# A change to a kernel

A Trainium2 kernel in raw Bass. Each change is traced through the code before it is run; then its result is given, and at the end why.

## The inputs

The reference program's inputs, by name, type and shape:

~~~text
x: float32 [32, 128, 128]
ctx_1024: float32 [32, 77, 128]
L0_xattn_Wq: float32 [128, 128]
L0_xattn_bq: float32 [128]
L0_xattn_Wk: float32 [128, 128]
L0_xattn_bk: float32 [128]
L0_xattn_Wv: float32 [128, 128]
L0_xattn_bv: float32 [128]
L0_xattn_Wo: float32 [128, 128]
L0_xattn_bo: float32 [128]
L0_ffn_Wg: float32 [8, 128]
L0_ffn_W1: float32 [8, 256, 128]
L0_ffn_b1: float32 [8, 256]
L0_ffn_W2: float32 [8, 256, 128]
L0_ffn_b2: float32 [8, 256]
L0_ffn_W3: float32 [8, 128, 256]
L0_ffn_b3: float32 [8, 128]
L1_xattn_Wq: float32 [128, 128]
L1_xattn_bq: float32 [128]
L1_xattn_Wk: float32 [128, 128]
L1_xattn_bk: float32 [128]
L1_xattn_Wv: float32 [128, 128]
L1_xattn_bv: float32 [128]
L1_xattn_Wp: float32 [128, 128]
L1_xattn_bp: float32 [128]
L1_ffn_rW: float32 [128, 8]
L1_ffn_rb: float32 [8]
L1_ffn_W1: float32 [8, 128, 512]
L1_ffn_b1: float32 [8, 512]
L1_ffn_W2: float32 [8, 512, 128]
L1_ffn_b2: float32 [8, 128]
L1_ffn_sW1: float32 [2, 128, 512]
L1_ffn_sb1: float32 [2, 512]
L1_ffn_sW2: float32 [2, 512, 128]
L1_ffn_sb2: float32 [2, 128]
~~~

## The kernel

This version passes the check below. Parts that the changes do not touch are left out, as marked.

~~~python
import numpy as np
import concourse.bass as bass
from concourse import mybir
from contextlib import ExitStack
F32 = mybir.dt.float32
F32R = mybir.dt.float32r
BF16 = mybir.dt.bfloat16
F16 = mybir.dt.float16
I32 = mybir.dt.int32
ALU = mybir.AluOpType
ACT = mybir.ActivationFunctionType
AX = mybir.AxisListType
P = 128
NT = 32
NK = 77
H = 16
DH = P // H
HG = 4
# ... lines 19 to 23 left out
BLK = 256
NBIG, NSMALL = 31, 9
NB = NBIG + NSMALL
F0, F1 = 256, 512
UP = 512
NC0, NC1 = F0 // P, F1 // P
B0 = UP + F0
B1 = UP + F1
W0C = B0 + 2 * NC0 + P
# ... lines 33 to 41 stand in the diff
NTOK = NT * P
PITCH = NTOK + P
DSMALL, DBIG = 7, 3
SPARE = DSMALL * P + DBIG * BLK
NSLOT = 32
GT = 4
NGRP = NT // GT
# ... lines 49 to 52 left out
SPAN = HALF * NK
NCK = -(-SPAN // P)
# ... lines 55 to 77 left out
def constants():
# ... lines 79 to 91 left out
    c[:, K_LE:K_INDEX] = np.concatenate([BLK * le, P * le])
    i = np.arange(NSLOT)
    c[:, K_INDEX:K_SPARE] = np.concatenate([BLK * (i - NBIG), P * (i - NSMALL)])
    spare = E * PITCH + DSMALL * P
    c[:, K_SPARE:K_DONE] = np.repeat([spare + DBIG * BLK, spare], NSLOT)
    c[:, K_DONE:K_BASE] = [stored(l * NB + NSTILL + (k - NSTILL) % NYB) for l in range(2) for k in range(NYB)]
# ... lines 98 to 106 left out
def tiles_of(u):
    return 2 if ORDER[u % NB][0] == "b" else 1
def column_of(u):
    kind, i = ORDER[u % NB]
    return i if kind == "b" else NSLOT + i
def may_be_spare(u):
    kind, i = ORDER[u % NB]
    return i < (DBIG if kind == "b" else DSMALL)
def stored(u):
    return 16 * sum(tiles_of(w) for w in range(u % NYB, u, NYB))
def chunk_of(b):
    return b % 3 + 2 * (b // 3)
def value_pieces():
    out = []
    for h in range(HALF):
        for c in range(NCK):
            f0, f1 = max(h * NK, c * P), min((h + 1) * NK, (c + 1) * P)
            if f0 < f1:
                b = 3 * (h // HG) + c - 2 * (h // HG)
                out.append((h, f0 - h * NK, f1 - h * NK, f0 - c * P, b * 32 + h % HG * DH))
# ... lines 127 to 130 left out
U_LAST = NGRP - 1
SETS = ((0, 3), (3, 5), (5, NGRP))
def spread_constants():
    c = np.zeros((P, D_N), np.float32)
    k, f = np.arange(P), np.arange(P)
    for t in range(GT):
        for b in range(6):
            for r in range(P):
                h = (P * chunk_of(b) + r) // NK
# ... lines 140 to 142 left out
        src = 32 * (f // 32) + HG * t + f % 32 // DH
        c[:, D_X + t * P:D_X + (t + 1) * P] = k[:, None] == src[None, :]
    return c
def after(eng, sem, count):
    if isinstance(count, int) and count <= 0:
        return
    eng.wait_ge(sem, count)
def live(n):
    return 0 <= n < NGRP
# ... lines 152 to 163 left out
def build(nc, a, out):
    ctx = ExitStack()
    with ctx:
        sems = {}
        def S(name):
            if name not in sems:
                sems[name] = ctx.enter_context(nc.semaphore(name))
            return sems[name]
        def sb(name, shape, dt=F32):
            return ctx.enter_context(nc.sbuf_tensor(name, shape, dt))
# ... lines 174 to 181 stand in the diff
        wa = sb("wa", [P, W_N])
        wq0, wk0, wv0, wo0 = (wa[:, i:i + P] for i in (W_Q0, W_K0, W_V0, W_O0))
        wq1, wk1, wv1, wp1 = (wa[:, i:i + P] for i in (W_Q1, W_K1, W_V1, W_P1))
        wr = [wa[:, i:i + E] for i in (W_R0, W_R1)]
        qk_col = wa[:, 0:4]
        bias = sb("bias", [P, 6, P])
        rb = sb("rb", [P, E])
        tri = sb("tri", [P, P], BF16)
        pairm = sb("pairm", [P, P], BF16)
        same = sb("same", [P, P], BF16)
        ones_b = sb("ones_b", [P, 1], BF16)
        ones_row = sb("ones_row", [1, P])
        ident = cst[:, K_ID:K_TRI]
# ... lines 195 to 206 stand in the diff
        top = sb("top", [P, TOPK, CT])
        first = sb("first", [P, TOPK, CT])
        high_ = [sb(f"high{i}", [P, CT], I32) for i in range(2)]
        oh = sb("oh", [P, NT, TOPK, E], BF16)
        delta = [sb(f"delta{i}", [P, CT]) for i in range(2)]
# ... lines 212 to 234 left out
        e_i = sb("e_i", [1, 3, 2 * NSLOT], I32)
        erow = sb("erow", [1, 3, 2 * NSLOT])
        mark = sb("mark", [1, 1])
        low_i = sb("low_i", [1, len(SETS) * NYB], I32)
        low = sb("low", [1, len(SETS) * NYB])
# ... lines 240 to 249 stand in the diff
        cxk = wide + hS
        yS = [sb(f"yS{i}", [P, GT * P]) for i in range(2)]
        ctx_all = xeT_all[:, 0:NT * NK]
        dcst = xeT_all[:, NT * NK:NT * NK + D_N]
        pT = [[w[:] for w in ws] for ws in (wide, hS)]
        kblk = [[b[i][:].rearrange("p c n -> p (c n)")[:, k * HG * NK:(k + 1) * HG * NK]
                 for b, k in ((hT, 0), (hT, 1), (hT, 2), (hg, 0))] for i in range(2)]
        qT4 = yS
        xn0, xnT0, oT0, xeT0 = lent[0][:, 0:512], lent[0][:, 512:1024], lent[1][:, 0:512], lent[1][:, 512:1024]
        xn4, xnT4 = (hT[0][:, 2 * i:2 * i + 2, :].rearrange("p c n -> p (c n)") for i in range(2))
        oT4 = hT[1][:, 0:2, :].rearrange("p c n -> p (c n)")
# ... lines 261 to 270 left out
        table = sb("table", [1, 1])
        pairs = [ctx.enter_context(nc.psum_tensor(f"pair{i}", [P, 1024], F32)) for i in range(4)]
        bank = [p[:, i * 512:(i + 1) * 512] for p in pairs for i in range(2)]
        nums = pairs[1][:].rearrange("p (t c) -> p t c", t=GT)
        xs_dram = [nc.dram_tensor(f"xs_sorted{l}", (E * PITCH + SPARE, ROW), F32).ap() for l in range(2)]
        y_dram = [nc.dram_tensor(f"y_tok{l}", (TOPK * NTOK + E * P + SPARE, P), F32).ap() for l in range(2)]
        block = ctx.enter_context(nc.Block())
        def vm(u, t):
            at = (GT * (u % 2) + t) * VB
            return w_all[:, at:at + VB]
        def vm_count(n):
            return 16 * (NVP * n - NVA) if n > 0 else 0
        def value_stage(u):
            at = V_STAGE + u % 2 * GT * P
            return w_all[0:NK, at:at + GT * P]
        def kvm(g):
            return kvm_all[:, g * GT * KVC:(g + 1) * GT * KVC].rearrange("p (t c) -> p t c", t=GT)
        def unit_columns(n):
            return (3, NCK - 3)[n % 2] * P
# ... lines 290 to 292 left out
            return 5 if u == U_LAST else 6
        def kept_bank(u):
            return 5 if u == U_LAST else 6
        def logit_bank(u):
# ... lines 297 to 302 stand in the diff
        def _(sp):
            def inputs(t0, t1, name):
                sp.dma_start(x_sb[:, t0:t1, :], a["x"][t0:t1].rearrange("b s d -> s b d")).then_inc(S(name), 16)
            def row(i, n, name):
                sp.dma_start(bias[:, i, :], a[n].partition_broadcast(P)).then_inc(S(name), 16)
            def contexts(t0, t1, name):
                sp.dma_start(ctx_all[:, t0 * NK:t1 * NK].rearrange("d (t k) -> d t k", k=NK),
                             a["ctxT"][t0:t1].rearrange("t d k -> d t k")).then_inc(S(name), 16)
            for k in range(NEARLY):
                inputs(k * GT, (k + 1) * GT, f"x_in{k}")
                contexts(k * GT, (k + 1) * GT, f"ctx_in{k}")
            sp.dma_start(dcst, a["dcst"]).then_inc(S("dcst_in"), 16)
            def values(u):
# ... lines 316 to 318 left out
                blocks = w_all[:, at:at + GT * VB].rearrange("p (x c) -> p x c", c=VB // 2)
# ... lines 320 to 325 left out
            inputs(NEARLY * GT, NT, f"x_in{NEARLY}")
# ... lines 327 to 331 left out
            for l in range(2):
                for k in range(0, SPARE, BLK):
                    n = min(BLK, SPARE - k)
                    sp.dma_start(xs_dram[l][E * PITCH + k:E * PITCH + k + n, :], a["pads"][E * P + k:E * P + k + n, :])\
                        .then_inc(S("blocks_padded"), 16)
            for u in range(1, NGRP):
                values(u)
            def routed(l):
                wsrc = a[f"w{l}"]
                wc = (W0C, W1C)[l]
                def block_weights(u):
                    after(sp, S("y_sum"), u - NWB + 1)
                    b = column_of(u)
                    e = sp.value_load(e_i[0:1, 0, b:b + 1], min_val=0, max_val=E - 1)
                    sp.dma_start(w_blk[u % NWB][:, 0:wc], wsrc[bass.ds(e, 1)].rearrange("o p c -> p (o c)"))\
                        .then_inc(S(f"w_in{u % NWB}"), 16)
                def block_rows(u):
                    after(sp, S(f"y_out{u % NYB}"), stored(u - NXR + NYB))
                    b, n = column_of(u), tiles_of(u)
                    r = sp.value_load(e_i[0:1, 1, b:b + 1], min_val=0, max_val=E * PITCH + SPARE - n * P)
                    if u < first_real:
                        count = sp.value_load(e_i[0:1, 2, b:b + 1], min_val=1, max_val=3)
                        sp.wait_ge(S("sorted"), count)
# ... lines 355 to 361 stand in the diff
                u0, u1 = l * NB, (l + 1) * NB
                first_real = next(u for u in range(u0, u1) if not may_be_spare(u))
                sp.wait_ge(S("tails"), l + 1)
                for k in range(0, E - 3):
                    tail_rows(k)
                sp.wait_ge(S("emap"), l + 1)
                sp.wait_ge(S("blocks_padded"), 16 * 2 * -(-SPARE // BLK))
                for k in range(AHEAD):
                    if k < NWB:
                        block_weights(u0 + k)
                    block_rows(u0 + k)
                for u in range(u0, u1):
                    if u + NWB < u1:
                        block_weights(u + NWB)
                    if u + AHEAD < u1:
                        block_rows(u + AHEAD)
# ... lines 378 to 382 left out
                results(l, 0, "low_in", range(NGRP))
                for i, (g0, g1) in enumerate(SETS):
                    for k in range(NYB):
                        if g1 < NGRP:
                            sp.wait_ge(S(f"y_out{k}"), landed[(i + 1) * NYB + k])
                        else:
                            sp.wait_ge(S(f"y_out{k}"), stored(u1 + k))
# ... lines 390 to 398 left out
            sp.wait_ge(S("stored"), 16 * NGRP)
        @block.gpsimd
        def _(pool):
# ... lines 402 to 404 left out
            g.memset(ones_row[:], 1.0).then_inc(S("pool_const"), 1)
            g.memset(mark[:], 0.0).then_inc(S("sorted"), 1)
            g.memset(w_all[:, 0:2 * GT * VB], 0.0).then_inc(S("pool_const"), 1)
            for i in range(2):
                g.memset(sm[i][:, SPAN:NCK * P], 0.0).then_inc(S("pool_const"), 1)
# ... lines 410 to 417 left out
            def inverse_std(l, w, name, u):
                pool.wait_ge(S(f"{name}_var"), NGRP * l + u + 1)
                if name == "ln" and l == 0:
                    after(pool, S("xn_ready0"), u)
                link(g.tensor_scalar(ve4[w][:], mv4[w][:, :, 1], EPS, None, ALU.add))
                link(g.tensor_tensor(rstd4[w][:], ve4[w][:], half4[:], ALU.pow))
                link(g.tensor_tensor(nmr4[w][:], mv4[w][:, :, 0], rstd4[w][:], ALU.mult))
                g.tensor_scalar(nmr4[w][:], nmr4[w][:], -1.0, None, ALU.mult).then_inc(S(f"{name}_norm"), 1)
            def gate_exp(l, c):
# ... lines 427 to 432 left out
                for i, op in ((0, ALU.add), (1, ALU.subtract)):
# ... lines 434 to 442 left out
            def attention0():
                def residual_bias(u):
# ... lines 445 to 447 left out
                    g.tensor_tensor(xg, xg, bias[:, 0, :].unsqueeze(1).to_broadcast([P, GT, P]), ALU.add)\
                        .then_inc(S("x_bias0"), 1)
                def keys(u):
                    pool.wait_ge(S("kf_ready"), u + 1)
                    after(pool, S("s_done"), 2 * GT * (u - 1))
                    for t in range(GT):
                        last = g.tensor_tensor(kblk[u % 2][t].rearrange("p (h k) -> p h k", h=HG),
                                               kf4[:, t * NK:(t + 1) * NK].unsqueeze(1).to_broadcast([P, HG, NK]),
                                               cst[:, K_H4:K_REV].unsqueeze(2).to_broadcast([P, HG, NK]), ALU.mult)
                    last.then_inc(S("kblk_ready"), 1)
                for v in range(-1, NGRP):
# ... lines 459 to 490 left out
            def attention1():
                for u in range(-2, NGRP + 2):
# ... lines 493 to 501 left out
            def results(l):
                for u in range(l * NB, (l + 1) * NB):
                    pool.wait_ge(S("y_ready"), u + 1)
                    for t in range(tiles_of(u)):
                        g.indirect_dma_start(y_dram[l], bass.IndirectOffsetOnAxis(
                            ap=xr[u % NXR][:, t, P:P + 1].bitcast(I32), axis=0), ysb[u % NYB][:, t, :], None)\
# ... lines 508 to 519 left out
        def _(act):
            s_ = nc.scalar
            def first_row(i, n):
                act.dma_start(bias[:, i, :], a[n].partition_broadcast(P)).then_inc(S("bias_in0"), 16)
            act.dma_start(wa[:, 0:W_HEAD], a["wa"][:, 0:W_HEAD]).then_inc(S("head_in"), 16)
            act.dma_start(cst[:], a["cst"]).then_inc(S("cst_in"), 16)
            act.dma_start(wa[:, W_HEAD:W_N], a["wa"][:, W_HEAD:W_N]).then_inc(S("wa_in"), 16)
# ... lines 527 to 533 stand in the diff
            def normed(w, t, dst, src):
                return s_.activation(dst, src, ACT.Identity, bias=nmr4[w][:, t:t + 1], scale=rstd4[w][:, t:t + 1])
            def keep_input(l, u):
                act.wait_ge(S("lne_norm"), NGRP * l + u + 1)
                for t in range(GT):
# ... lines 539 to 541 left out
            def norm_input(l, u, dst):
                act.wait_ge(S("ln_norm"), NGRP * l + u + 1)
# ... lines 544 to 550 left out
            def context_values(g):
                act.wait_ge(S("cx_vals"), g + 1)
                copy_out(kvm(g)[0:NK, :, 0:P], bank[2 + g % 2][0:NK, :].rearrange("k (t d) -> k t d", t=GT))\
                    .then_inc(S("cx_v"), 1)
            def context_exp(g):
                act.wait_ge(S("cx_sub"), g + 1)
                s_.activation(cxk[g][0:NK, :], cxk[g][0:NK, :], ACT.Exp).then_inc(S("cx_exp"), 1)
            def attention0():
                def exps(T, gs):
                    for gr in gs:
# ... lines 561 to 565 left out
                        s_.activation(pT[T % 2][gr][:, 0:n], bank[2 + gr % 2][:, 0:n], ACT.Exp, scale=SCALE)\
# ... lines 567 to 573 left out
                def expanded(u):
                    act.wait_ge(S("rdx_done"), u + 1)
                    copy_out(rdx[:], bank[rdx_bank(u)][:]).then_inc(S("rdx_ready"), 1)
                def key_features(u):
                    act.wait_ge(S("k_done"), u + 1)
                    after(act, S("kblk_ready"), u)
                    s_.activation(kf4[:], bank[7][:, 0:GT * NK], ACT.Identity, bias=qk_col[:, 1:2])\
                        .then_inc(S("kf_ready"), 1)
                def values_kept(u):
# ... lines 583 to 586 left out
                    copy_out(value_stage(u), bank[7 if u else 5][0:NK, :]).then_inc(S("v_kept"), 1)
                def queries(u):
                    act.wait_ge(S("q_done0"), u + 1)
                    after(act, S("s_done"), 2 * GT * (u - 1))
                    s_.activation(qT4[u % 2][:], bank[7][:], ACT.Identity, bias=qk_col[:, 0:1])\
                        .then_inc(S("qT_ready"), 1)
                def first_values():
                    act.wait_ge(S("v_kept"), 1)
                    blocks = w_all[:, 0:GT * VB].rearrange("p (x c) -> p x c", c=VB // 2)
# ... lines 596 to 635 left out
                for g in range(1, NGRP):
                    context_exp(g)
                    if live(g + 3):
                        context_values(g + 3)
            def routed(l):
# ... lines 641 to 656 stand in the diff
                    up(u)
            attention0()
            routed(0)
            def attention1():
                def gelu(u, k):
                    i = (16 * (u - 1) - 8 + k) // 2
                    if 0 <= i < NC1S * NGRP:
# ... lines 664 to 666 left out
                        s_.activation(hS[i % 4][:], bank[4 + i % 2][:], ACT.Gelu, bias=w_sh[:, col:col + 1])\
# ... lines 668 to 671 left out
                def shared_out(u):
# ... lines 673 to 676 left out
                    s_.activation(yS[u % 2][:], bank[6][:], ACT.Identity, bias=sb2[:], scale=1.0 / NSH)\
                        .then_inc(S("sy_ready"), 1)
                for u in range(-1, NGRP + 2):
# ... lines 680 to 685 left out
                    if u == NGRP + 1:
                        tail_rows(1, 5)
                    if live(u):
                        act.wait_ge(S("f_sub"), u + 1)
                        s_.activation(e4, qb4, ACT.Exp).then_inc(S("f_exp"), 1)
# ... lines 691 to 693 left out
                    if u == NGRP + 1:
# ... lines 695 to 698 left out
                    if u == NGRP + 1:
# ... lines 700 to 712 left out
            for g in range(NGRP):
# ... lines 714 to 717 left out
        def _(dve):
# ... lines 719 to 724 left out
            def choose(l, c, k):
# ... lines 726 to 729 left out
                if k == 0:
                    after(dve, S("delta"), NCH * l + c)
                    src = lg[:, ts, :]
                else:
                    src = lg2[:]
                    link(v.scalar_tensor_tensor(src, oh[:, ts, 0, :], -BIG, lg[:, ts, :], ALU.mult, ALU.add))
                link(v.reduce_max(top[:, k, :], src, AX.X))
                link(v.tensor_tensor(eqs[:], src, over_e(top[:, k, :]), ALU.is_equal))
                link(v.tensor_tensor(eqs[:], eqs[:], rev, ALU.mult))
                link(v.reduce_max(first[:, k, :], eqs[:], AX.X))
                link(v.tensor_tensor(oh[:, ts, k, :], rev, over_e(first[:, k, :]), ALU.is_equal))
                if k == 1:
# ... lines 742 to 744 left out
                    v.tensor_scalar(high_[c % 2][:], top[:, 0, :], float(NTOK), None, ALU.mult).then_inc(S("delta"), 1)
# ... lines 746 to 749 left out
            def gates(l, c):
# ... lines 751 to 755 left out
                link(v.tensor_scalar(wsum[:, 0:ct], ex, 1.0, None, ALU.add))
                link(v.reciprocal(gate[0][:, ts], wsum[:, 0:ct]))
                link(v.tensor_tensor(gate[1][:, ts], ex, gate[0][:, ts], ALU.mult))
            def slots(l, c):
# ... lines 760 to 766 left out
                link(v.tensor_tensor(posn[:, 0:n, :], rank_bank(l)[:, 0:n * E].rearrange("p (c e) -> p c e", e=E),
                                     cst[:, K_BASE:K_N].unsqueeze(1).to_broadcast([P, n, E]), ALU.add))
                link(v.tensor_tensor(posn[:, 0:n, :], posn[:, 0:n, :], oh[:, ts, :, :].rearrange("p t c e -> p (t c) e"),
                                     ALU.mult))
                link(v.reduce_sum(slot[:, 0:n], posn[:, 0:n, :], AX.X))
                v.tensor_copy(slot_i[:, c * n:(c + 1) * n], slot[:, 0:n]).then_inc(S("slots"), 1)
            def region_tails(l):
                dve.wait_ge(S("counts"), l + 1)
                link(v.tensor_tensor(tail[:], bank[4 - l][0:1, 0:E], cst[0:1, K_BASE:K_N], ALU.add))
                v.tensor_copy(tail_i[:], tail[:]).then_inc(S("tails"), 1)
            def block_list(l):
                link(v.tensor_scalar(cnt[:], bank[4 - l][0:1, 0:E], float(P - 1), None, ALU.add))
# ... lines 779 to 782 left out
                link(v.scalar_tensor_tensor(til[:, 1, :], til[:, 0, :], -2.0, til[:, 1, :], ALU.mult, ALU.add))
                link(v.tensor_tensor(upto[:], til[:].unsqueeze(2).to_broadcast([1, 2, E, E]),
                                     cst[0:1, K_LE:K_INDEX].rearrange("p (k a b) -> p k a b", k=2, a=E), ALU.mult))
                link(v.reduce_sum(cum[:], upto[:], AX.X))
                link(v.tensor_scalar(excess[:], cum[:, 0, E - 1:E], float(-NBIG * BLK), 0.0, ALU.add, ALU.max))
                link(v.tensor_tensor(split[:], cum[:, 0, :], excess[:].to_broadcast([1, E]), ALU.min))
                link(v.tensor_tensor(edge[:, 0, 1:E + 1], cum[:, 0, :], split[:], ALU.subtract))
                link(v.tensor_tensor(edge[:, 1, 1:E + 1], cum[:, 1, :], split[:], ALU.add))
                def over_slots(ap):
                    return ap.unsqueeze(2).to_broadcast([1, 2, NSLOT, E])
                link(v.tensor_tensor(index[:], cst[0:1, K_INDEX:K_SPARE].rearrange("p (k i) -> p k i", k=2),
                                     edge[:, :, E:E + 1].to_broadcast([1, 2, NSLOT]), ALU.add))
# ... lines 795 to 797 left out
                link(v.tensor_scalar(erow[:, 0, :], erow[:, 0, :], -1.0, 0.0, ALU.add, ALU.max))
                link(v.tensor_scalar(erow[:, 2, :].rearrange("p (k i) -> p k i", k=2), inside[:, :, :, 0], float(l + 1), 1.0,
                                     ALU.mult, ALU.add))
# ... lines 801 to 803 left out
                link(v.tensor_tensor(base[:, 1, :], base[:, 1, :], whole[:], ALU.add))
                link(v.tensor_tensor(inside[:], inside[:], over_slots(base[:]), ALU.mult))
                link(v.reduce_max(spare[:], inside[:], AX.X))
                row = erow[:, 1, :].rearrange("p (k i) -> p k i", k=2)
                link(v.scalar_tensor_tensor(row, index[:], 0.0, cst[0:1, K_SPARE:K_DONE].rearrange("p (k i) -> p k i", k=2),
                                            ALU.is_lt, ALU.mult))
                link(v.tensor_tensor(row, row, index[:], ALU.add))
                link(v.tensor_tensor(row, row, spare[:], ALU.add))
                v.tensor_copy(e_i[:], erow[:]).then_inc(S("emap"), 1)
            def low_counts(l):
                n = len(SETS)
                link(v.tensor_tensor(until[:], pre[:], edge[:, 0, E - 1:E].to_broadcast([1, n]), ALU.add))
                link(v.tensor_tensor(below[:, :, NSTILL:NB], index[:, 0, ISTILL:NBIG].unsqueeze(1)
                                     .to_broadcast([1, n, NB - NSTILL]),
                                     until[:].unsqueeze(2).to_broadcast([1, n, NB - NSTILL]), ALU.is_lt))
# ... lines 819 to 821 left out
                link(v.scalar_tensor_tensor(low[:].rearrange("p (i k) -> p i k", i=n),
                                            low[:].rearrange("p (i k) -> p i k", i=n), float(2 * 16), done, ALU.mult, ALU.add))
                v.tensor_copy(low_i[:], low[:]).then_inc(S("low_set"), 1)
            def routed(l):
                bcol = B0 + NC0
# ... lines 827 to 841 stand in the diff
                def outputs(u):
                    n = tiles_of(u)
# ... lines 844 to 850 stand in the diff
                    v.tensor_tensor(y, y, xr[u % NXR][:, 0:n, P + 1:P + 2].to_broadcast([P, n, P]), ALU.mult)\
# ... lines 852 to 864 stand in the diff
                        low_counts(l)
            def shared_add(g):
                dve.wait_ge(S("sT_done"), g + 1)
                xg = x_sb[:, GT * g:GT * (g + 1), :].rearrange("p t d -> p (t d)")
                v.tensor_tensor(xg, xg, bank[7][:], ALU.add).then_inc(S("sx_added"), 1)
            def combine(l, g, c, done):
                dve.wait_ge(S(("low_in", "high_in")[c] + str(g)), 16 * (l + 1))
                xg = x_sb[:, GT * g:GT * (g + 1), :]
                v.tensor_tensor(xg, xg, xa[:, GT * g:GT * (g + 1), c, 0:P], ALU.add).then_inc(S(done), 1)
# ... lines 874 to 884 left out
            def context_shift(g):
                k = heads(bank[g % 2][0:NK, :])
                dve.wait_ge(S("cx_keys"), g + 1)
                after(dve, S("cx_sub"), g)
                link(v.reduce_max(cxm[0:NK, 0, :], k, AX.X))
                v.tensor_tensor(heads(cxk[g][0:NK, :]), k, cxm[0:NK, 0, :].unsqueeze(2).to_broadcast([NK, GT * H, DH]),
                                ALU.subtract).then_inc(S("cx_sub"), 1)
            def context_soft(g, step):
                cx = heads(cxk[g][0:NK, :])
                if step == 0:
                    dve.wait_ge(S("cx_exp"), g + 1)
                    after(dve, S("cx_soft"), g)
                    link(v.reduce_sum(cxm[0:NK, 1, :], cx, AX.X))
                if step == 1:
                    link(v.reciprocal(cxm[0:NK, 2, :], cxm[0:NK, 1, :]))
                if step == 2:
                    v.tensor_tensor(cx, cx, cxm[0:NK, 2, :].unsqueeze(2).to_broadcast([NK, GT * H, DH]), ALU.mult)\
                        .then_inc(S("cx_soft"), 1)
            def context_kept(g):
# ... lines 904 to 907 left out
                v.tensor_tensor(kv[:, :, :, 0:P], got[:, :, :, 0:P],
                                cst[:, K_BD:K_H16].unsqueeze(1).unsqueeze(1).to_broadcast([P, 2, 2, P]), ALU.mult)
                v.tensor_tensor(kv[:, :, :, P:P + H],
                                cst[:, K_H16:K_H4].unsqueeze(1).unsqueeze(1).to_broadcast([P, 2, 2, H]),
                                got[:, :, :, P:P + 1].to_broadcast([P, 2, 2, H]), ALU.mult).then_inc(S("kvm_ready"), 1)
            def attention0():
                def score(ab):
                    return pairs[0][:].rearrange("q (b c) -> q b c", b=2)[:, :, 0:HG * NK]\
# ... lines 916 to 919 left out
                def score_sub(T, ab):
                    after(dve, S("t_done"), NG * (T - 1) + 2 * ab + 2)
                    v.tensor_tensor(sm[ab][:, 0:SPAN].rearrange("q (b h k) -> q b h k", b=2, k=NK), score(ab),
                                    smax[ab][:].rearrange("q (b h) -> q b h", b=2).unsqueeze(3)
                                    .to_broadcast([P, 2, HG, NK]), ALU.subtract).then_inc(S("s_sub"), 1)
                def tiles(u):
                    return x_sb[:, GT * u:GT * (u + 1), :]
                def inverse_sums(u):
                    dve.wait_ge(S("pvd_done"), GT * (u + 1))
                    v.reciprocal(rden[:], bank[5][:, 0:P]).then_inc(S("rden"), 1)
# ... lines 930 to 934 left out
                def output(u):
                    dve.wait_ge(S("rdx_ready"), u + 1)
                    dve.wait_ge(S("pvn_done"), GT * (u + 1))
                    v.tensor_tensor(oT0, bank[4][:], rdx[:], ALU.mult).then_inc(S("o_ready0"), 1)
                def residual(u):
                    dve.wait_ge(S("proj_done0"), u + 1)
                    dve.wait_ge(S("x_bias0"), u + 1)
                    v.tensor_tensor(tiles(u), tiles(u), bank[proj_bank(u)][:].rearrange("p (t d) -> p t d", t=GT), ALU.add)\
# ... lines 943 to 953 left out
                def second_window(v_, s):
# ... lines 955 to 966 left out
                    if s == (3 if v_ < 0 else 1) and live(v_ + 2):
                        dve.wait_ge(S(f"x_in{min(v_ + 2, NEARLY)}"), 16)
# ... lines 969 to 980 left out
                v.tensor_copy(rden[:], qk_col[:, 2:3].to_broadcast([P, P])).then_inc(S("bv_wide"), 1)
                dve.wait_ge(S("kvm_const"), 1)
                for T in range(-GT, NT):
# ... lines 984 to 992 left out
                    if T == -2:
                        dve.wait_ge(S("bv_done"), 1)
                        dve.wait_ge(S("bias_in0"), 32)
                        v.tensor_tensor(bias[:, 0, :], bank[6][:, 0:P], bias[:, 1, :], ALU.add)\
# ... lines 997 to 1001 left out
                v.tensor_copy(rden[:], qk_col[:, 3:4].to_broadcast([P, P])).then_inc(S("bv_wide"), 1)
# ... lines 1003 to 1026 left out
                v.tensor_tensor(bias[:, 5, :], bank[5][:, 0:P], bias[:, 5, :], ALU.add).then_inc(S("bias1_ready"), 1)
            attention0()
            routed(0)
            def shared_bias():
# ... lines 1031 to 1033 left out
                v.tensor_scalar(sb2[:], sb2[:], 1.0 / NSH, None, ALU.mult).then_inc(S("sb2_ready"), 1)
            def attention1():
# ... lines 1036 to 1059 left out
                def output(u):
# ... lines 1061 to 1069 left out
                    v.tensor_tensor(o4, o4, e4, ALU.add).then_inc(S("o_ready1"), 1)
# ... lines 1071 to 1120 left out
            for g0, g1 in SETS:
                for g in range(g0, g1):
                    dve.wait_ge(S("sx_added"), g + 1)
# ... lines 1124 to 1128 left out
        def _(pe):
            mm = nc.tensor.matmul
            def one(out_, l_, r_):
                return mm(out_, l_, r_, start=True, stop=True)
            def turn(out_, in_):
                return nc.tensor.transpose(out_, in_, ident)
            oh2 = oh[:].rearrange("p t c e -> p (t c e)")
            def column_sums(l, c):
# ... lines 1137 to 1139 left out
                one(rank_bank(l)[0:n, 0:1], oh2[:, c * n:(c + 1) * n], ones_b[:]).then_inc(S("colsum"), 1)
            def ranks(l, c):
# ... lines 1142 to 1148 left out
                mm(o_, csum[0:n, c, :], pairm[0:n, 0:n], start=False, stop=True).then_inc(S("ranks"), 1)
# ... lines 1150 to 1180 left out
            def attention0():
# ... lines 1182 to 1208 left out
                def weighted(T):
# ... lines 1210 to 1216 left out
                    for i in range(3):
                        for gr in range(NG):
                            r = slice(32 * gr, 32 * gr + 32)
                            at = (gr * 3 + i) * 32
                            last = mm(tile(bank[4], t)[r, :], vm(u, t)[:, at:at + 32], weights_of(T, gr, i),
                                      start=(i == 0), stop=(i == 2))
                    last.then_inc(S("pvn_done"), 1)
                def summed(T):
# ... lines 1225 to 1227 left out
                    if t == 0:
                        after(pe, S("rden"), u)
                    pe.wait_ge(S("exp_done"), NG * (T + 1))
                    for i in range(3):
                        for gr in range(NG):
                            r = slice(32 * gr, 32 * gr + 32)
                            at = (t * 6 + gr % 2 * 3 + i) * 32
                            last = mm(bank[5][r, 0:P], dcst[:, at:at + 32], weights_of(T, gr, i),
                                      start=(t == 0 and i == 0), stop=(t == GT - 1 and i == 2))
                    last.then_inc(S("pvd_done"), 1)
                def logits(u):
                    pe.wait_ge(S("xeT_ready0"), u + 1)
                    for t in range(GT):
                        last = one(bank[logit_bank(u)][:, t * E:(t + 1) * E], tile(xeT0, t), wr[0])
                    last.then_inc(S("logit_done0"), 1)
                def expand(u):
                    pe.wait_ge(S("rden"), u + 1)
                    if u != U_LAST:
                        after(pe, S("lg_ready0"), u)
                    for t in range(GT):
                        last = one(tile(bank[rdx_bank(u)], t), dcst[:, D_X + t * P:D_X + (t + 1) * P], rden[:])
                    last.then_inc(S("rdx_done"), 1)
                def kept_turned(u):
# ... lines 1251 to 1253 left out
                    for t in range(GT):
                        last = turn(tile(bank[kept_bank(u)], t), xa[:, GT * u + t, 0, 0:P])
                    last.then_inc(S("xeT_done0"), 1)
                def keys(u):
# ... lines 1258 to 1261 left out
                    one(bank[7][:, 0:GT * NK], wk0, ctx_all[:, u * GT * NK:(u + 1) * GT * NK])\
                        .then_inc(S("k_done"), 1)
                def values(u):
# ... lines 1265 to 1267 left out
                    for t in range(GT):
                        at = (GT * u + t) * NK
                        last = one(tile(bank[7 if u else 5], t)[0:NK, :], ctx_all[:, at:at + NK], wv0)
# ... lines 1271 to 1278 left out
                def query(u):
                    pe.wait_ge(S("xnT_ready0"), u + 1)
                    one(bank[7][:], wq0, xnT0).then_inc(S("q_done0"), 1)
                def project(u):
                    pe.wait_ge(S("o_ready0"), u + 1)
                    for t in range(GT):
                        last = one(tile(bank[proj_bank(u)], t), tile(oT0, t), wo0)
                    last.then_inc(S("proj_done0"), 1)
                for T in range(-GT, NT):
# ... lines 1288 to 1325 left out
                    if T == -3:
                        pe.wait_ge(S("bv_wide"), 1)
                        one(bank[6][:, 0:P], rden[:], wo0).then_inc(S("bv_done"), 1)
# ... lines 1329 to 1352 left out
                one(bank[5][:, 0:P], rden[:], wp1).then_inc(S("bv_done"), 1)
                for g in range(3, NGRP):
# ... lines 1355 to 1357 left out
            def routed(l):
                nc_ = (NC0, NC1)[l]
                nu = UP // P
                u0, u1 = l * NB, (l + 1) * NB
# ... lines 1362 to 1398 stand in the diff
            pe.wait_ge(S("cx_v"), NGRP)
            routed(0)
            pe.wait_ge(S("y_sum"), NB)
            for g in range(NGRP - 2):
                if g == NGRP - 3:
# ... lines 1404 to 1406 left out
            def attention1():
                def tile(ap, t):
                    return ap[:, t * P:(t + 1) * P]
                def half(u, k):
                    i, down = divmod(16 * (u - 1) - 8 + k, 2)
                    if not down and 0 <= i < NC1S * NGRP:
                        shared_up(i)
                    if down and 1 <= i <= NC1S * NGRP:
                        shared_down(i - 1)
                def shared_up(i):
                    g, c = divmod(i, NC1S)
                    s, c = divmod(c, NC1)
                    pe.wait_ge(S("xeT_ready1"), g + 1)
                    after(pe, S("sh_ready"), i - 1)
                    one(bank[4 + i % 2][:], w_sh[:, s * B1 + c * P:s * B1 + (c + 1) * P],
                        xeT_all[:, g * GT * P:(g + 1) * GT * P]).then_inc(S("sup_done"), 1)
                def shared_down(i):
                    g, c = divmod(i, NC1S)
                    s, k = divmod(c, NC1)
# ... lines 1426 to 1429 left out
                    mm(bank[6][:], w_sh[:, wd:wd + P], hS[i % 4][:], start=(c == 0), stop=(c == NC1S - 1))\
                        .then_inc(S("sdown_step"), 1)
                def shared_turn(u):
                    pe.wait_ge(S("sy_ready"), u + 1)
                    pe.wait_ge(S("slots"), NCH + min(u + 2, NGRP))
                    after(pe, S("sx_added"), u)
                    for t in range(GT):
                        last = turn(tile(bank[7], t), tile(yS[u % 2], t))
                    last.then_inc(S("sT_done"), 1)
                def turns(src, name):
                    for t in range(GT):
                        last = turn(tile(bank[0], t), src(t))
# ... lines 1442 to 1446 left out
                def query(u):
                    pe.wait_ge(S("xnT_ready1"), u + 1)
                    after(pe, S("x_added1"), u)
                    for t in range(GT):
                        last = one(tile(bank[1], t), tile(xnT4, t), wq1)
# ... lines 1452 to 1459 left out
                def logits(u):
                    pe.wait_ge(S("xeT_ready1"), u + 1)
                    for t in range(GT):
                        last = one(bank[1][:, t * E:(t + 1) * E], tile(xeT_all, GT * u + t), wr[1])
                    last.then_inc(S("logit_done1"), 1)
                def values(u):
                    pe.wait_ge(S("eT_ready1"), u + 1)
                    if u == 0:
                        pe.wait_ge(S("kvm_ready"), NGRP)
                    for t in range(GT):
                        last = one(nums[:, t, 0:KVC], tile(eT4, t), kvm_all[:, (GT * u + t) * KVC:(GT * u + t + 1) * KVC])
# ... lines 1471 to 1474 left out
                def project(u):
                    pe.wait_ge(S("oT_ready1"), u + 1)
                    for t in range(GT):
                        last = one(tile(bank[1], t), tile(oT4, t), wp1)
                    last.then_inc(S("proj_done1"), 1)
                for u in range(NGRP + 2):
# ... lines 1481 to 1488 left out
                    if u == 0:
                        for g in range(NGRP - 2, NGRP):
# ... lines 1491 to 1507 left out
                    if live(u - 1):
                        after(pe, S("sx_added"), u - 2)
# ... lines 1510 to 1525 left out
def kernel(**inputs):
# ... lines 1527 to 1549 left out
    pads = np.zeros((E * P + SPARE, ROW), np.float32)
# ... lines 1551 to 1564 left out
~~~

## The check

Each version is built for the chip and then run in the instruction-level simulator with its race detector on. The run must end, and the outputs must be finite and agree with the reference within bounds. A version can fail by a data race, a semaphore race, a deadlock, NaN or inf, wrong values, a read of memory that it has not written, or a refusal by the build. The simulator fills memory that was never written with NaN and refuses most reads of bytes that still belong to an earlier tile.

## Change 1, to the kernel above

~~~diff
--- before.py
+++ after.py
@@ -33,9 +33,10 @@
 W1C = B1 + NC1 + P
 WSC = NSH * B1 + NSH * NC1 + NSH
 WMAX = max(W0C, W1C)
-NWB = 5
-NXR = 8
-AHEAD = NXR - 2
+NWB = 6
+NXR = 12
+AHEAD = 8
+DEEP = 3
 NYB = 4
 NQ = NB // NYB
 ROW = P + 2
@@ -174,8 +175,9 @@
         x_sb = sb("x_sb", [P, NT, P])
         xa = sb("xa", [P, NT, TOPK, ROW])
         ids = sb("ids", [P, NPAIR], I32)
-        w_all = sb("w_all", [P, NWB * WMAX])
-        w_blk = [w_all[:, i * WMAX:(i + 1) * WMAX] for i in range(NWB)]
+        early = sb("early", [P, 4300])
+        w_all = sb("w_all", [P, (NWB - 1) * WMAX])
+        w_blk = [w_all[:, i * WMAX:(i + 1) * WMAX] for i in range(NWB - 1)] + [early[:, 0:WMAX]]
         w_sh = sb("w_sh", [P, WSC])
         sb2 = sb("sb2", [P, 1])
         cst = sb("cst", [P, K_N])
@@ -195,12 +197,12 @@
         kvm_all = sb("kvm_all", [P, NT * KVC])
         wide = [sb(f"wide{g}", [P, 512]) for g in range(NG)]
         smax = [sb(f"smax{i}", [P, 2 * HG]) for i in range(2)]
-        sm = [sb(f"sm{i}", [P, NCK * P]) for i in range(2)]
-        kf4 = sb("kf4", [P, GT * NK])
-        rden = sb("rden", [P, P])
-        rdx = sb("rdx", [P, GT * P])
+        sm = [early[:, i * NCK * P:(i + 1) * NCK * P] for i in range(2)]
+        kf4 = early[:, 3328:3328 + GT * NK]
+        rden = early[:, 4148:4148 + P]
+        rdx = early[:, 3636:3636 + GT * P]
         cxm = sb("cxm", [P, 3, GT * H])
-        lent = [sb(f"lent{i}", [P, 1024])[:] for i in range(2)]
+        lent = [early[:, 1280 + i * 1024:1280 + (i + 1) * 1024] for i in range(2)]
         lg = sb("lg", [P, NT, E])
         lg2 = sb("lg2", [P, CT, E])
         eqs = sb("eqs", [P, CT, E])
@@ -240,10 +242,11 @@
         pre = sb("pre", [1, len(SETS)])
         until = sb("until", [1, len(SETS)])
         below = sb("below", [1, len(SETS), NYB * NQ])
-        xr = [sb(f"xr{i}", [P, 2, ROW]) for i in range(NXR)]
-        xT = [sb(f"xT{i}", [P, BLK]) for i in range(2)]
-        hg = [sb(f"hg{i}", [P, NC0, BLK]) for i in range(2)]
-        hT = [sb(f"hT{i}", [P, NC1, BLK]) for i in range(2)]
+        xr = [sb(f"xr{i}", [P, 2, ROW]) for i in range(8)] + \
+             [early[:, 3072 + i * 2 * ROW:3072 + (i + 1) * 2 * ROW].rearrange("p (t d) -> p t d", t=2) for i in range(NXR - 8)]
+        xT = [sb(f"xT{i}", [P, BLK]) for i in range(2)] + [early[:, 2816:2816 + BLK]]
+        hg = [sb(f"hg{i}", [P, NC0, BLK]) for i in range(2)] + [early[:, 2304:2304 + NC0 * BLK].rearrange("p (c n) -> p c n", c=NC0)]
+        hT = [sb(f"hT{i}", [P, NC1, BLK]) for i in range(2)] + [early[:, 1280:1280 + NC1 * BLK].rearrange("p (c n) -> p c n", c=NC1)]
         ysb = [sb(f"ysb{i}", [P, 2, P]) for i in range(NYB)]
         xeT_all = sb("xeT_all", [P, NT * P])
         hS = [sb(f"hS{i}", [P, GT * P]) for i in range(4)]
@@ -297,6 +300,11 @@
             return 7 if u == U_LAST else 6
         def rank_bank(l):
             return bank[6 + l]
+        def rows_in(u):
+            i = u % NXR
+            if i < 8:
+                return f"xr_in{i}", 16 * (u // NXR)
+            return f"x_in{i - 8}", 16 * (u // NXR + 1)
         def chunk(w, c, n):
             return w[:, c * n:(c + 1) * n]
         @block.sync
@@ -355,7 +363,7 @@
                     if u == first_real:
                         sp.wait_ge(S("sorted"), l + 2)
                     sp.dma_start(xr[u % NXR][:, 0:n, :], xs_dram[l][bass.ds(r, n * P), :].rearrange("(p t) d -> p t d", t=n))\
-                        .then_inc(S(f"xr_in{u % NXR}"), 16)
+                        .then_inc(S(rows_in(u)[0]), 16)
                 def tail_rows(k):
                     r = sp.value_load(tail_i[0:1, k:k + 1], min_val=0, max_val=(E - 1) * PITCH + NTOK)
                     sp.dma_start(xs_dram[l][bass.ds(r, P), :], a["pads"][k * P:(k + 1) * P, :]).then_inc(S("xs_padded"), 16)
@@ -527,7 +535,7 @@
             first_row(1, "bo0")
             first_row(3, "bk1")
             act.wait_ge(S("pool_const"), 8)
-            s_.activation(table[:], ones_row[:, 0:1], ACT.Exp).then_inc(S("table"), 1)
+            s_.activation(table[:], ones_row[:, 0:1], ACT.Exp)
             act.wait_ge(S("head_in"), 16)
             def copy_out(dst, src):
                 return s_.activation(dst, src, ACT.Copy)
@@ -641,16 +649,16 @@
                 nc_ = (NC0, NC1)[l]
                 bcol = (B0, B1)[l]
                 def up(u):
-                    k, w, n = u % 2, w_blk[u % NWB], tiles_of(u) * P
+                    k, w, n = u % DEEP, w_blk[u % NWB], tiles_of(u) * P
                     for c in range(nc_):
                         src = chunk(bank[2 * k + c // 2], c % 2, BLK)[:, 0:n]
                         act.wait_ge(S("up_done"), 2 * u + c // 2 + 1)
                         if l == 0:
-                            after(act, S("h_ready"), NC0 * (u - 2) + c + 1)
+                            after(act, S("h_ready"), NC0 * (u - DEEP) + c + 1)
                             s_.activation(hg[k][:, c, 0:n], src, ACT.Silu, bias=w[:, bcol + c:bcol + c + 1])\
                                 .then_inc(S("silu_done"), 1)
                         else:
-                            after(act, S("down_done"), u - 1)
+                            after(act, S("down_done"), u - DEEP + 1)
                             s_.activation(hT[k][:, c, 0:n], src, ACT.Gelu, bias=w[:, bcol + c:bcol + c + 1])\
                                 .then_inc(S("h_ready"), 1)
                 for u in range(l * NB, (l + 1) * NB):
@@ -827,15 +835,15 @@
                 ycol = (B0 + 2 * NC0, B1 + NC1)[l]
                 def copy_x(u):
                     dve.wait_ge(S("xT_done"), u + 1)
-                    after(dve, S("up_done"), 2 * (u - 1))
+                    after(dve, S("up_done"), 2 * (u - DEEP + 1))
                     n = tiles_of(u) * P
-                    v.tensor_copy(xT[u % 2][:, 0:n], bank[6][:, 0:n]).then_inc(S("xT_ready"), 1)
+                    v.tensor_copy(xT[u % DEEP][:, 0:n], chunk(bank[6], u % 2, BLK)[:, 0:n]).then_inc(S("xT_ready"), 1)
                 def gated(u):
-                    k, w, n = u % 2, w_blk[u % NWB], tiles_of(u) * P
+                    k, w, n = u % DEEP, w_blk[u % NWB], tiles_of(u) * P
                     for c in range(NC0):
                         dve.wait_ge(S("silu_done"), NC0 * u + c + 1)
                         dve.wait_ge(S("up_done"), 2 * u + 2)
-                        after(dve, S("down_done"), u - 1)
+                        after(dve, S("down_done"), u - DEEP + 1)
                         v.scalar_tensor_tensor(hT[k][:, c, 0:n], chunk(bank[2 * k + 1], c, BLK)[:, 0:n],
                                                w[:, bcol + c:bcol + c + 1], hg[k][:, c, 0:n], ALU.add, ALU.mult)\
                             .then_inc(S("h_ready"), 1)
@@ -844,7 +852,7 @@
                     y = ysb[u % NYB][:, 0:n, :]
                     dve.wait_ge(S("down_done"), u + 1)
                     after(dve, S(f"y_out{u % NYB}"), stored(u))
-                    v.tensor_tensor(y, bank[4 + u % 2][:, 0:n * P].rearrange("p (t d) -> p t d", t=n),
+                    v.tensor_tensor(y, chunk(bank[7], u % 2, BLK)[:, 0:n * P].rearrange("p (t d) -> p t d", t=n),
                                     w_blk[u % NWB][:, ycol:ycol + P].unsqueeze(1).to_broadcast([P, n, P]), ALU.add)\
                         .then_inc(S("y_sum"), 1)
                     dve.wait_ge(S("y_sum"), u + 1)
@@ -852,13 +860,14 @@
                         .then_inc(S("y_ready"), 1)
                 u0, u1 = l * NB, (l + 1) * NB
                 copy_x(u0)
-                for u in range(u0, u1 + 2):
-                    if u + 1 < u1:
-                        copy_x(u + 1)
-                    if u >= u0 + 2:
-                        outputs(u - 2)
-                    if u < u1 and l == 0:
-                        gated(u)
+                copy_x(u0 + 1)
+                for u in range(u0, u1 + 3):
+                    if u + 2 < u1:
+                        copy_x(u + 2)
+                    if u0 < u <= u1 and l == 0:
+                        gated(u - 1)
+                    if u >= u0 + 3:
+                        outputs(u - 3)
                     if l == 0 and u < 3 * NGRP:
                         context_soft(*divmod(u, 3))
                     if u == u0 + 3 * NGRP:
@@ -1362,37 +1371,41 @@
                 def h_count(u):
                     return NC0 * NB * l + nc_ * (u - u0)
                 def turn_x(u):
-                    pe.wait_ge(S(f"xr_in{u % NXR}"), 16 * (u // NXR + 1))
-                    after(pe, S("xT_ready"), u)
+                    name, earlier = rows_in(u)
+                    pe.wait_ge(S(name), earlier + 16)
+                    after(pe, S("xT_ready"), u - 1)
                     for t in range(tiles_of(u)):
-                        last = turn(bank[6][:, t * P:(t + 1) * P], xr[u % NXR][:, t, 0:P])
+                        last = turn(chunk(bank[6], u % 2, BLK)[:, t * P:(t + 1) * P], xr[u % NXR][:, t, 0:P])
                     last.then_inc(S("xT_done"), 1)
                 def up(u):
-                    k, w, n = u % 2, w_blk[u % NWB], tiles_of(u) * P
+                    k, w, n = u % DEEP, w_blk[u % NWB], tiles_of(u) * P
                     pe.wait_ge(S("xT_ready"), u + 1)
                     pe.wait_ge(S(f"w_in{u % NWB}"), 16 * (u // NWB + 1))
-                    after(pe, S("h_ready"), h_count(max(u - 1, u0)))
+                    after(pe, S("h_ready"), h_count(max(u - DEEP + 1, u0)))
                     for c in range(nu):
                         last = one(chunk(bank[2 * k + c // 2], c % 2, BLK)[:, 0:n], chunk(w, c, P), xT[k][:, 0:n])
                         if c % 2 == 1:
                             last.then_inc(S("up_done"), 1)
                 def down(u):
-                    k, w = u % 2, w_blk[u % NWB]
+                    k, w = u % DEEP, w_blk[u % NWB]
                     after(pe, S("y_sum"), u - 1)
+                    if u == NB:
+                        pe.wait_ge(S("sx_added"), NGRP)
                     pe.wait_ge(S("h_ready"), h_count(u + 1))
                     for t in range(tiles_of(u)):
                         for c in range(nc_):
-                            last = mm(bank[4 + k][:, t * P:(t + 1) * P], hT[k][:, c, t * P:(t + 1) * P],
+                            last = mm(chunk(bank[7], u % 2, BLK)[:, t * P:(t + 1) * P], hT[k][:, c, t * P:(t + 1) * P],
                                       chunk(w, nu + c, P), start=(c == 0), stop=(c == nc_ - 1))
                     last.then_inc(S("down_done"), 1)
                 turn_x(u0)
-                for u in range(u0, u1 + 1):
-                    if u + 1 < u1:
-                        turn_x(u + 1)
+                turn_x(u0 + 1)
+                for u in range(u0, u1 + 2):
+                    if u + 2 < u1:
+                        turn_x(u + 2)
                     if u < u1:
                         up(u)
-                    if u > u0:
-                        down(u - 1)
+                    if u > u0 + 1:
+                        down(u - 2)
             attention0()
             pe.wait_ge(S("emap"), 1)
             pe.wait_ge(S("bias1_ready"), 1)
~~~

### Trace

1. Hunks in order.
- Constants: NWB 5 to 6, NXR 8 to 12, AHEAD 6 to 8, new DEEP = 3.
- SBUF: a new `early` of 4300 columns. `w_all` becomes `(NWB - 1) * WMAX`. `w_blk[5]` lies in `early`.
- `sm`, `kf4`, `rden`, `rdx` and `lent` become slices of `early`.
- `xr[8..11]`, `xT[2]`, `hg[2]` and `hT[2]` become slices of `early`.
- `rows_in` reuses semaphores x_in0 to x_in3, and `block_rows` increments through it.
- ACT loses the `table` increment. Its `up` uses `u % DEEP`.
- DVE: `copy_x` reads halves of bank 6, `gated` uses three slots, `outputs` reads halves of bank 7, and the loop lags by three.
- PE: `turn_x`, `up` and `down` follow the same slots, with a new wait on sx_added.

2. Layout of `early`. WMAX = max(900, 1156) = 1156. SPAN is consistent with 8 * 77 = 616, so NCK = 5.
- Old users: sm 0..1280, lent 1280..3328, kf4 3328..3636, rdx 3636..4148, rden 4148..4276.
- New users: w_blk[5] 0..1156, hT[2] 1280..2304, hg[2] 2304..2816, xT[2] 2816..3072, xr[8..11] 3072..4112.

Neither group overlaps itself, and both end below 4300. The removed tensors held 4276 columns, so growth is 96 bytes. `w_all` keeps 5 * 1156 columns.

3. Can a routed user of `early` meet an attention user? The first writer is SP's `block_weights(5)`, with `after(sp, S("y_sum"), 0)` giving no wait. It stands behind `sp.wait_ge(S("emap"), l + 1)`. emap(0) depends on the counts of all tokens, hence on the logits of the last group. Those follow project, `o_ready0`, `rdx_ready`, pvn_done, exp_done and the transposes of `sm`. The Pool reads of `kf4` precede the scores through `kblk_ready`. `rden` is not overlaid. The old accesses are therefore ordered before emap. In the printed part of attention1, only hT[0] and hT[1] are lent, and neither moved.

4. Do the row counts hold? For u = 8, `rows_in` gives ("x_in0", 16), and the wait is 32: 16 from the input load and 16 from the row DMA. For u = 20 it gives 32, so the wait is 48, which again matches. For u = 11 the name is x_in3, which needs NEARLY of at least 3. That constant is left out, so nothing is concluded from it. The input loads have finished before emap, so no different increment can meet the later waits.

5. Reuse of xr. `stored(u - NXR + NYB)` needs NXR to be a multiple of NYB, and 12 is. For u = 12 it is stored(4), the stores of unit 0 on y_out0. For u = 8, stored(0) = 0, and slot 8 had no earlier unit. Weights: unit 6 waits for y_sum 1, which is after unit 0 leaves w_blk[0]. The wait `16 * (u // 6 + 1)` counts w_in correctly.

6. Three-deep slots.
- xT: `copy_x(3)` waits for up_done 2, so unit 0 has been read.
- up banks: units 0, 1, 2 use banks 0-1, 2-3 and 4-5. `up(3)` waits for h_count(1), so unit 0's banks have been read.
- hg: Silu of unit 3, c = 0 waits for h_ready 1.
- hT: `gated(3)` waits for down_done 1, and the Gelu branch waits for down_done `u - DEEP + 1`.

At layer 1, u = 40 has k = 1 and writes bank 3, which held counts(1). `up(40)` waits for its weights, which SP issued only after emap 2. That closes it.

7. Does the deeper pipeline stall? Take the middle trip u = 10.
- SP's `block_weights(16)` wants y_sum 11, hence `outputs(10)` in DVE trip 13.
- That trip first does `copy_x(15)` and `gated(12)`. Rows through 17 and weights through 15 are already issued.
- `down(10)` in PE trip 12 follows `turn_x(14)`, which wants xT_ready 13 from DVE trip 10. It also follows `up(12)`, which wants h_count(10) from `gated(9)` in DVE trip 10.
- `down(10)` then wants `gated(10)` from trip 11 and y_sum 9 from trip 11.

No cycle appears. On the last trips, PE runs to u1 + 1 and reaches `down(39)`. DVE runs to u1 + 2 and reaches `outputs(39)`.

8. Bank 7 entering layer 1. `pe.wait_ge(S("sx_added"), NGRP)` stands before `down(40)`, so shared_add has read the bank. `shared_turn` had waited on the slots that read rank_bank(1). In layer 0 the attention users of bank 7 precede emap, and PE waits for `S("emap"), 1`.

9. Bank 6 during the pipeline. `turn_x(u)` writes `chunk(bank[6], u % 2, BLK)`, columns 0..255 or 256..511 of one 2 KiB bank. Its wait is now `after(pe, S("xT_ready"), u - 1)`, formerly u.
- First trip: `turn_x(0)` increments xT_done, which frees DVE's `copy_x(0)` to read columns 0..255 on all partitions. `turn_x(1)` follows with `after(pe, ..., 0)`, which is no wait, and only its row semaphore. PE can write columns 256..511 while DVE reads the same bank.
- Middle trip: `turn_x(12)` waits for xT_ready 11, meaning copies 0..10. `copy_x(11)` was released by `turn_x(11)` and may be running. The preceding `up(9)` demanded only xT_ready 10.

Does another wait order `copy_x(11)` before `turn_x(12)`? The row wait comes from SP's DMA, whose own waits concern older units. No printed wait does. The columns are disjoint, but the Trainium skill on PSUM says that TensorE writing and VectorE reading one bank and quadrant at once raises PSUM_COLLISION even on disjoint columns, and that guarding must be by bank. Every quadrant is shared here.

10. Bank 7 has the same shape. `down(u)` waits for y_sum u - 1, so outputs through u - 2 are done. `outputs(u - 1)` reads the other half of bank 7 while `down(u)` may write. The removed line used `bank[4 + u % 2]`, two separate banks, and the old `turn_x` waited for the preceding copy. Both protections are gone.

11. Remaining places. `table` is written by ACT with no increment. No printed line waits on that name; omitted lines cannot be checked. The new slices are fp32, on the same 128 partitions and element-aligned, so their operands stay legal. The ISA-level accumulation flags stay safe in split banks: each transpose starts and stops alone, and each `down` column group closes before the next opens.

12. Weighing. Slots, counts and the `early` overlay close. Steps 9 and 10 leave PE and VectorE unordered on banks 6 and 7. The bank 6 pair is met first, at units 0 and 1 of layer 0, and recurs on nearly every trip. A PSUM bank conflict is the expected first failure. The doubt is whether the detector treats disjoint halves of a bank as a conflict.

Verdict before the run: it fails with a data race (chance of passing: 36 in 100).

### Result

The version failed with a data race.

~~~text
PsumBankConflict: PSUM bank conflict (core 0): DVE READ(pair3) and the earlier PE WRITE(pair3) both use PSUM bank 6, partitions 0-31, and nothing orders them: the earlier instruction is PE instruction #1560 and engine DVE is only synchronized with PE instructions through #1559.
Prior Instruction I-11592 :  PE Matmult wait:S[xr_in1]>=16 out=[dt.float32@pair3_set+256:[[1024, 128], [1, 128]]] in=[dt.float32@cst_set:[[940, 128], [1, 128]], dt.float32@xr1_set:[[260, 128], [1, 128]]] start_tensor_calc=True stop_tensor_calc=True is_transpose=True tile_size=(128, 128) tile_position=(0, 0)  update:S[xT_done]++1
Current Instruction I-7546 : DVE TensorCopy wait:S[xT_done]>=1 out=[dt.float32@xT0_set:[[256, 128], [1, 128]]] in=[dt.float32@pair3_set:[[1024, 128], [1, 128]]]  update:S[xT_ready]++1
~~~

## Trying a fix

Step 9 found it. PE #1560, with its `xr_in1` wait and output at `pair3` column 256, is `turn_x(1)`; the `xT_done>=1` read is `copy_x(0)`, both on bank 6. Step 10's bank 7 needs the same cure: each PE write must await the preceding VectorE read.

~~~diff
--- before.py
+++ after.py
@@ -1374,5 +1374,5 @@
                     name, earlier = rows_in(u)
                     pe.wait_ge(S(name), earlier + 16)
-                    after(pe, S("xT_ready"), u - 1)
+                    after(pe, S("xT_ready"), u)
                     for t in range(tiles_of(u)):
                         last = turn(chunk(bank[6], u % 2, BLK)[:, t * P:(t + 1) * P], xr[u % NXR][:, t, 0:P])
@@ -1389,5 +1389,5 @@
                 def down(u):
                     k, w = u % DEEP, w_blk[u % NWB]
-                    after(pe, S("y_sum"), u - 1)
+                    after(pe, S("y_sum"), u)
                     if u == NB:
                         pe.wait_ge(S("sx_added"), NGRP)
~~~

`turn_x(u)` now follows `copy_x(u - 1)`, and `down(u)` follows the bank read of `outputs(u - 1)`, so neither bank has two users at once. The new waits close no cycle: `down(u)` in PE trip u + 2 needs `outputs(u - 1)` in DVE trip u + 2, whose `copy_x(u + 4)` and `gated(u + 1)` need only earlier PE work. The remaining risk lies in NEARLY, which sets the `x_in3` count, and in left-out users of `early`. Chance of passing: 77 in 100.

The patched version passed the check.

The pass confirms the two raised counts with the rest of the change in place; only the one in `turn_x` restores the old count, since `down` waited for `u - 1` before the change; neither was run alone, and nothing ran on a chip. The patch cures the fault, giving up the overlap of one half's PE write with the other half's VectorE read. "need only earlier PE work" omits ACT: `gated(u + 1)` also waits on `silu_done`. The chance given rested on left-out lines, for NEARLY and for the users of `early`.

## Why change 1 failed

The Trainium skill's PSUM page decides it: a TensorE write and a VectorE access in one bank and quadrant conflict even at disjoint columns, so the guard goes by bank and quadrant, not by column. On a chip an overlap of the two raises PSUM_COLLISION, status 1004, and the read mostly returns wrong data. Before the change, a wait for `u` protected the single turn bank, and two separate output banks made `u - 1` enough for `down`.

The trace in hindsight. Step 9 decided it and named the very pair. Two details there are false, both for the first trip. For "to read columns 0..255", the message shows the copy reading 128 columns, 0..127, so unit 0 has one tile. For "PE can write columns 256..511", the write at +256 covers 128 columns, 256..383, and already carries the `xT_done` increment, so unit 1 has one tile too.

Step 10's second fault, `down(1)` against `outputs(0)` in bank 7, follows from the code, but no run showed it: the first conflict ended the check, and the patched version orders that pair as well.

The first result settles step 12's doubt: the detector does count disjoint halves of a bank as a conflict. Step 4 (NEARLY) and step 11 (`table`) rested on left-out lines; the patched version ran to its end with both parts kept. Step 2 inferred HALF from 8 * 77.

To carry over. When a change makes two buffers column halves of one PSUM bank, whether it relaxes a reuse wait or keeps one that was enough for separate banks, check that the waits order any two accesses by different engines to the same bank and quadrant, whichever half each one touches.
